# A change to a kernel

A Trainium2 kernel in raw Bass. Each change is traced through the code before it is run; then its result is given, and at the end why.

## The inputs

The reference program's inputs, by name, type and shape:

~~~text
L0_attn_x: float32 [1, 4096, 256]
L0_attn_w_in: float32 [512, 256]
L0_attn_b_in: float32 [512]
L0_attn_A: float32 [256, 64]
L0_attn_Bm: float32 [256, 64]
L0_attn_Cm: float32 [256, 64]
L0_attn_Dv: float32 [256]
L0_attn_w_out: float32 [256, 256]
L0_attn_b_out: float32 [256]
L0_attn_g_norm: float32 [256]
L0_ffn_wg: float32 [256, 8]
L0_ffn_w1: float32 [8, 256, 1024]
L0_ffn_b1: float32 [8, 1024]
L0_ffn_w2: float32 [8, 1024, 256]
L0_ffn_b2: float32 [8, 256]
L1_attn_Wq_down: float32 [256, 1024]
L1_attn_Wk_down: float32 [256, 1024]
L1_attn_Wv_down: float32 [256, 1024]
L1_attn_Wq_up_c: float32 [64, 8]
L1_attn_Wq_up_e: float32 [64, 8]
L1_attn_Wk_up_c: float32 [64, 8]
L1_attn_Wk_up_e: float32 [64, 8]
L1_attn_Wv_up: float32 [64, 16]
L1_attn_Wc: float32 [256, 256]
L1_ffn_input_ids: int32 [2, 128]
L1_ffn_gate_w: float32 [16, 256]
L1_ffn_gate_b: float32 [16]
L1_ffn_w13: float32 [16, 256, 256]
L1_ffn_w2: float32 [16, 256, 128]
L1_ffn_w13_s: float32 [256, 256]
L1_ffn_w2_s: float32 [256, 128]
~~~

## The kernel

This version passes the check below. Parts that the changes do not touch are left out, as marked.

~~~python
from contextlib import ExitStack
import concourse.bass as bass
from concourse import mybir
P = 128
ACT = mybir.ActivationFunctionType
ALU = mybir.AluOpType
AX = mybir.AxisListType
F32 = mybir.dt.float32
BF16 = mybir.dt.bfloat16
U32 = mybir.dt.uint32
F32R = mybir.dt.float32r
T = 4096
D = 256
DH = D // P
TS = 2
TP = T // TS
NS = 64
NT = T // P
NPAIR = TP // P
CH = 512
# ... lines 21 to 26 left out
E_MOE = 8
K_MOE = 2
HID = 1024
CAP = K_MOE * ((T + E_MOE - 1) // E_MOE)
SLOTS = E_MOE * CAP
RMS_EPS = 1e-6
LN_EPS = 1e-5
HIGH, LOW = 0, 1
SPLIT = ((HIGH, HIGH), (LOW, HIGH), (HIGH, LOW))
# ... lines 36 to 38 left out
    def __init__(self, sem, base=0):
        self.sem, self.base, self.n = sem, base, 0
# ... lines 41 to 46 left out
        sb, sem = k.sbuf(ctx), k.stage_sem
        xT = sb("xsT", [P, DH, TP])
# ... lines 49 to 56 left out
        const_ready, squares, meansq, root, scaled = (sem(n) for n in (
            "ones_ready", "squares_ready", "meansq_ready", "root_ready", "scaled_ready"))
        inv_ready, projected, drained, sigmoid, gated = (sem(n) for n in (
            "inv_rms_ready", "xz_ready", "xz_drained", "gate_sigmoid", "gate_done"))
        NC = TP // CH
        ps = k.psum
        block = ctx.enter_context(nc.Block())
        @block.sync
        def _(sp):
            for c in range(NC):
                sp.dma_start(xT[:, :, c * CH:(c + 1) * CH],
                             a["xs_T"].rearrange("(h p) t -> p h t", p=P)[:, :, c * CH:(c + 1) * CH]).then_inc(x_in[c], 16)
                if c == 0:
                    sp.dma_start(g[:, :], a["g_norm"].rearrange("(h p) -> p h", p=P),
                                 allow_slow_non_contiguous=True).then_inc(gb_in, 16)
                    sp.dma_start(b[:, :], a["b_in"].rearrange("(e p) -> p e", p=P),
                                 allow_slow_non_contiguous=True).then_inc(gb_in, 16)
                    sp.dma_start(w[:, :, :], a["w_in_T"].rearrange("(h p) e -> p h e", p=P)).then_inc(w_in, 16)
            sp.wait_ge(k.zeros_ready, 1)
            for e in range(8):
                sp.dma_start(a["inbox"][e * 1024:(e + 1) * 1024, :].rearrange("(s p) c -> p s c", p=P),
                             k.zeros[:, :].unsqueeze(1).to_broadcast([P, 8, D])).then_inc(k.inbox_zeroed, 16)
        @block.gpsimd
        def _(pool):
            pool.memset(k.ident[:, :], 0.0).then_inc(const_ready, 1)
            pool.memset(k.ones[:, :], 1.0).then_inc(const_ready, 1)
            pool.memset(k.eps[:, 0:1], RMS_EPS).then_inc(const_ready, 1)
            pool.memset(k.eps[:, 1:2], LN_EPS).then_inc(const_ready, 1)
            pool.memset(k.zeros[:, :], 0.0).then_inc(k.zeros_ready, 1)
            pool.wait_ge(const_ready, 4)
            pool.affine_select(out=k.ident[:, :], in_=k.ident[:, :], compare_op=ALU.not_equal, fill=1.0,
                               base=0, pattern=[[-1, P]], channel_multiplier=1).then_inc(const_ready, 1)
# ... lines 89 to 160 left out
        block = loc.enter_context(nc.Block())
        @block.sync
        def _(sp):
            for dst, src in ((k.A, a["A"]), (k.B, a["Bm"]), (cm, a["Cm"])):
                sp.dma_start(dst[:, :, :], src.rearrange("(h p) s -> p h s", p=P)).then_inc(ab_in, 16)
            sp.dma_start(k.Dv[:, :], a["Dv"].rearrange("(h p) -> p h", p=P), allow_slow_non_contiguous=True).then_inc(ab_in, 16)
            sp.dma_start(a["x_proj"].rearrange("(h p) t -> p h t", p=P), k.xpT[:, :, WARM:WARM + TP]).then_inc(k.x_saved, 16)
        @block.tensor
        def _(pe):
            pe.wait_ge(ab_in, 64)
            for h in range(DH):
                last = pe.matmul(k.psum[:, 1, 0:NS], k.ones[:, :], cm[:, h, :], start=(h == 0), stop=(h == DH - 1))
            last.then_inc(csum, 1)
        @block.vector
        def _(dve):
            dve.wait_ge(ab_in, 64)
            dve.tensor_copy(k.psum[:, 0, 0:DH * NS].rearrange("p (h s) -> p h s", h=DH), k.A[:, :, :]).then_inc(a_copied, 1)
            dve.wait_ge(csum, 1)
            dve.tensor_copy(k.csum[:, 0, :], k.psum[:, 1, 0:NS]).then_inc(copied, 1)
            dve.tensor_copy(k.csum[:, 1, :], k.psum[:, 1, 0:NS]).then_inc(copied, 1)
# ... lines 181 to 190 left out
        sb, sem = k.sbuf(ctx), k.stage_sem
# ... lines 192 to 201 left out
        ps = k.psum
        ha, A = ps[:, 3:5, :], ps[:, 0, 0:DH * NS].rearrange("p (h s) -> p h s", h=DH)
        block = ctx.enter_context(nc.Block())
# ... lines 205 to 221 left out
            def columns(B):
                return k.xpT[:, :, bass.ds(B * BL, TP)].rearrange("p h (c l) -> p h c l", l=LEN)[:, :, :, 0:BL]
# ... lines 224 to 336 left out
        block = loc.enter_context(nc.Block())
        @block.sync
        def _(sp):
            sp.dma_start(k.xpT[:, :, WARM:WARM + TP], a["x_proj"].rearrange("(h p) t -> p h t", p=P)).then_inc(back, 16)
            sp.wait_ge(back, 16)
# ... lines 342 to 344 left out
        sb, sem = k.sbuf(ctx), k.stage_sem
# ... lines 346 to 353 left out
        block = ctx.enter_context(nc.Block())
# ... lines 355 to 387 left out
        def _(act):
            with act.Fori(0, TP // U) as i:
                for t in range(U):
                    act.wait_ge(u_ready, i * U + t + 1)
                    act.activation(h[:, t % 2, :, :], u[:, t % 2, :, :], ACT.Tanh).then_inc(h_ready, 1)
# ... lines 393 to 397 left out
LNG = 4
class Norm:
    def __init__(self, k):
        self.k, self.turn = k, k.ln_turn
        k.ln_turn += 1
    def stats(self, dve, g):
        k = self.k
        added, aggregated, _, _, _ = k.ln_sems
        for n in range(g * LNG, (g + 1) * LNG):
            dve.bn_stats(k.stats[:, n, :], k.stream[:, n, :]).then_inc(added, 1)
        for n in range(g * LNG, (g + 1) * LNG):
            dve.wait_ge(added, NT * self.turn + n + 1)
            last = dve.bn_aggr(k.moments[:, n, :], k.stats[:, n, :])
        last.then_inc(aggregated, 1)
    def root(self, act, g):
        k = self.k
        _, aggregated, root, _, _ = k.ln_sems
        act.wait_ge(aggregated, NT // LNG * self.turn + g + 1)
        act.activation(k.rstd[:, g * LNG:(g + 1) * LNG], k.moments[:, g * LNG:(g + 1) * LNG, 1], ACT.Sqrt,
                       bias=k.eps[:, 1:2]).then_inc(root, 1)
    def apply(self, dve, g):
        k = self.k
        _, _, root, inv, normed = k.ln_sems
        dve.wait_ge(root, NT // LNG * self.turn + g + 1)
        dve.reciprocal(k.rstd[:, g * LNG:(g + 1) * LNG], k.rstd[:, g * LNG:(g + 1) * LNG]).then_inc(inv, 1)
        dve.wait_ge(inv, NT // LNG * self.turn + g + 1)
        for n in range(g * LNG, (g + 1) * LNG):
            last = dve.tensor_scalar(k.stream[:, n, :], k.stream[:, n, :], k.moments[:, n, 0:1], k.rstd[:, n:n + 1],
                                     ALU.subtract, ALU.mult)
        last.then_inc(normed, 1)
    def wait(self, eng, g):
        eng.wait_ge(self.k.ln_sems[4], NT // LNG * self.turn + g + 1)
NG_LN = NT // LNG
def project_out(nc, k, a):
    norm = Norm(k)
    assert CH == LNG * P
    with ExitStack() as ctx:
        sb, sem = k.sbuf(ctx), k.stage_sem
# ... lines 436 to 440 left out
        loaded, wg_in, z_ready, projected, added = (sem("po_" + n) for n in ("loaded", "wg_in", "z", "proj", "added"))
        x_in = [sem(f"po_x_in{g}") for g in range(NG_LN)]
        turned, copied, l_done, l_copied, scored = (sem("route_" + n) for n in ("turned", "copied", "l_done", "l_copied", "scored"))
        ps = k.psum
        block = ctx.enter_context(nc.Block())
        @block.sync
        def _(sp):
            for g in range(NG_LN):
                rows = slice(g * LNG // 2, (g + 1) * LNG // 2)
                sp.dma_start(k.stream[:, :, :].rearrange("p (i j) c -> p i (j c)", j=2)[:, rows, :],
                             a["x"].rearrange("(i p j) c -> p i (j c)", p=P, j=2)[:, rows, :]).then_inc(x_in[g], 16)
                if g == 0:
                    sp.dma_start(w[:, :, :], a["w_out_T"].rearrange("(h p) e -> p h e", p=P)).then_inc(loaded, 16)
            sp.dma_start(bo[:, :], a["b_out"].rearrange("(o e) -> o e", o=1)).then_inc(loaded, 16)
            sp.dma_start(wg[:, :, :], a["wg"].rearrange("(h p) e -> p h e", p=P)).then_inc(wg_in, 16)
        @block.vector
        def _(dve):
            NC = TP // CH
            for c in range(NC):
                cols = slice(c * CH, (c + 1) * CH)
# ... lines 461 to 495 left out
        def _(pe):
            def turn(g):
                norm.wait(pe, g)
                if g >= 1:
                    pe.wait_ge(copied, DH * g)
                for h in range(DH):
                    for t in range(LNG):
                        last = pe.transpose(ps[:, 4 + h, t * P:(t + 1) * P], k.stream[:, g * LNG + t, h * P:(h + 1) * P], k.ident[:, :])
                    last.then_inc(turned, 1)
# ... lines 505 to 539 left out
        block = loc.enter_context(nc.Block())
        @block.gpsimd
        def _(pool):
            pool.iota(iota_i[:, :], pattern=[[1, 16]], base=0, channel_multiplier=0).then_inc(made, 1)
            pool.memset(k.before[:, :], 1.0).then_inc(tri, 1)
            pool.wait_ge(tri, 1)
            pool.affine_select(out=k.before[:, :], in_=k.before[:, :], compare_op=ALU.is_ge, fill=0.0,
                               base=-1, pattern=[[1, P]], channel_multiplier=-1).then_inc(tri, 1)
        @block.vector
        def _(dve):
            dve.wait_ge(made, 1)
            dve.tensor_copy(k.iota[:, :], iota_i[:, :]).then_inc(made, 1)
def route_tokens(nc, k, a):
    with ExitStack() as ctx:
        sb, sem = k.sbuf(ctx), k.stage_sem
# ... lines 555 to 568 left out
        ps = k.psum
        block = ctx.enter_context(nc.Block())
        @block.tensor
        def _(pe):
            pe.wait_ge(step, 4)
            pe.matmul(ps[:, 6, 0:2 * P], k.before[:, :], pairs[:, :, :, :], start=True, stop=True)
            pe.matmul(ps[:, 5, 0:2 * P], k.ones[:, :], pairs[:, :, :, :], start=True, stop=True).then_inc(prefixed, 1)
        @block.scalar
        def _(act):
            act.wait_ge(gap, 1)
            act.activation(k.gate[:, 1, :], k.gate[:, 0, :], ACT.Exp).then_inc(es, 1)
# ... lines 580 to 634 left out
def experts(nc, k, a):
# ... lines 636 to 641 left out
    with ExitStack() as ctx:
        sb, sem = k.sbuf(ctx), k.stage_sem
# ... lines 644 to 657 left out
        turned, x_high, x_low, hidden, relued, hid_high, hid_low, summed, saved, y_out, y_free = (sem("moe_" + n) for n in (
            "turned", "x_high", "x_low", "hidden", "relued", "hid_high", "hid_low", "summed", "saved", "y_out", "y_free"))
        ps = k.psum
        block = ctx.enter_context(nc.Block())
# ... lines 662 to 687 left out
        def _(pe):
            def transposes(e, q):
# ... lines 690 to 695 left out
                last.then_inc(turned, 1)
            def body(e, more):
                pe.wait_ge(x_low, NQ * e + NQ + 2)
# ... lines 699 to 724 left out
        def _(act):
            act.sem_inc(hid_high, 4)
            def split_w1(e):
                act.wait_ge(w1_in, 16 * e + 16)
                act.activation(w1[:, HIGH, :, :], w1_raw[:, :, :], ACT.Copy).then_inc(w1_high, 1)
            def split_x(e, q):
                h, g = q // (ST // G), q % (ST // G)
                act.wait_ge(turned, NQ * e + q + 1)
                act.activation(xeT[:, HIGH, h, g * CH:(g + 1) * CH], ps[:, q % 2, :], ACT.Copy).then_inc(x_high, 1)
            def body(e, more):
                act.wait_ge(b1_ready, e + 1)
                for m in range(NM):
# ... lines 737 to 740 left out
                    act.activation(hT[:, HIGH, t, c * CH:(c + 1) * CH], ps[:, 2 + m % 4, :], ACT.Relu, bias=b1e[:, t:t + 1]).then_inc(hid_high, 1)
                    if m == 1:
                        act.wait_ge(w2_in, 16 * e + 16)
                        act.activation(w2[:, HIGH, :, :], w2_raw[:, :, :], ACT.Copy).then_inc(w2_high, 1)
# ... lines 745 to 753 left out
        def _(dve):
            dve.sem_inc(x_low, 2)
# ... lines 756 to 758 left out
            def biases(e):
                dve.tensor_copy(b1e[:, :], b1[:, bass.ds(e, 1), :].rearrange("p o t -> p (o t)")).then_inc(b1_ready, 1)
            def split_x(e, q):
                h, g = q // (ST // G), q % (ST // G)
                dve.wait_ge(x_high, NQ * e + q + 1)
                dve.tensor_tensor(xeT[:, LOW, h, g * CH:(g + 1) * CH], ps[:, q % 2, :],
                                  xeT[:, HIGH, h, g * CH:(g + 1) * CH].bitcast(F32), ALU.subtract).then_inc(x_low, 1)
            def body(e, more):
                for m in range(NM):
# ... lines 768 to 770 left out
                    dve.tensor_tensor(hT[:, LOW, t, c * CH:(c + 1) * CH], hid[:, m % 2, :],
                                      hT[:, HIGH, t, c * CH:(c + 1) * CH].bitcast(F32), ALU.subtract).then_inc(hid_low, 1)
# ... lines 773 to 775 left out
                for u in range(NY):
                    dve.wait_ge(summed, NY * e + u + 1)
                    dve.tensor_tensor(ye[:, 2 * u:2 * u + 2, :], ps[:, 6 + u % 2, :].rearrange("p (s d) -> p s d", s=2),
                                      b2[:, bass.ds(e, 1), :].to_broadcast([P, 2, D]), ALU.add).then_inc(saved, 1)
# ... lines 780 to 786 left out
        def _(pool):
            pool.sem_inc(y_free, 1)
            pool.wait_ge(k.inbox_zeroed, 16 * 8)
            for c in range(K_MOE):
                for n in range(NT):
                    pool.indirect_dma_start(out=a["inbox"], out_offset=bass.IndirectOffsetOnAxis(ap=k.put[:, c, n:n + 1], axis=0),
                                            in_=k.stream[:, n, :], in_offset=None,
                                            bounds_check=SLOTS - 1, oob_is_err=False).then_inc(k.scattered, 16)
            def split_w1(e):
                pool.wait_ge(w1_high, e + 1)
                pool.tensor_tensor(w1[:, LOW, :, :], w1_raw[:, :, :], w1[:, HIGH, :, :].bitcast(F32), ALU.subtract).then_inc(w1_low, 1)
            def body(e, more):
                pool.wait_ge(w2_high, e + 1)
                pool.tensor_tensor(w2[:, LOW, :, :], w2_raw[:, :, :], w2[:, HIGH, :, :].bitcast(F32), ALU.subtract).then_inc(w2_low, 1)
                if more:
                    split_w1(e + 1)
                pool.wait_ge(saved, NY * e + NY + 2)
                pool.dma_start(a["outbox"][bass.ds(e * CAP, CAP), :].rearrange("(s p) d -> p s d", p=P), ye[:, :, :]).then_inc(y_out, 16)
                pool.wait_ge(y_out, 16 * e + 16)
# ... lines 806 to 898 stand in the diff
LAT = 64
NCH = T // CH
QT = CH // P
NSPLIT = 3
PAIRS = [(0, 0), (0, 1), (0, 2), (1, 0), (1, 1), (2, 0)]
KROWS = len(PAIRS) * HD
MASKED = -1e30
def fold_weights(k, a, ctx):
    sb, sem = k.sbuf(ctx), k.stage_sem
    down = sb("down_sb", [P, 3, NH // 2, D])
    up = sb("up_sb", [P, 3, 2, HD])
    full = sb("fold_f32", [P, 3, DH, D])
    rot = sb("rot_f32", [P, 2, DH, P])
    zeroed, down_in, up_in, folded, copied, turned, high = (sem("fold_" + n) for n in (
        "zeroed", "down_in", "up_in", "folded", "copied", "turned", "high"))
    low = sem("fold_low")
    def sync(sp):
        for w, src in enumerate((a["wq_down_T"], a["wk_down_T"], a["wv_down_T"])):
            sp.dma_start(down[:, w, :, :], src.rearrange("(m p) c -> p m c", p=P)).then_inc(down_in, 16)
        sp.wait_ge(zeroed, 1)
        for g in range(2):
            rows = slice(g * LAT, (g + 1) * LAT)
            for w, (c, e) in enumerate(((a["wq_up_c"], a["wq_up_e"]), (a["wk_up_c"], a["wk_up_e"]))):
                sp.dma_start(up[rows, w, g, 0:HE], c).then_inc(up_in, 16)
                sp.dma_start(up[rows, w, g, HE:HD], e).then_inc(up_in, 16)
            sp.dma_start(up[rows, 2, g, :], a["wv_up"]).then_inc(up_in, 16)
    def tensor(pe):
        pe.wait_ge(down_in, 48)
        pe.wait_ge(up_in, 160)
        for w in range(3):
            for m in range(NH // 2):
                for c in range(DH):
                    at = c * D + m * 2 * HD
                    last = pe.matmul(k.psum[:, w, at:at + 2 * HD], down[:, w, m, c * P:(c + 1) * P],
                                     up[:, w, :, :].rearrange("p g d -> p (g d)"), start=True, stop=True)
        last.then_inc(folded, 1)
    def zeros(dve):
        dve.memset(up[:, :, :, :], 0.0).then_inc(zeroed, 1)
    def vector(dve):
        dve.wait_ge(folded, 1)
        for w in range(2):
            for c in range(DH):
                dve.tensor_copy(full[:, w, c, :].rearrange("p (r h d) -> p r h d", r=2, h=NH),
                                k.psum[:, w, c * D:(c + 1) * D].rearrange("p (h r d) -> p r h d", h=NH, r=2))
        dve.tensor_copy(full[:, 2, :, :], k.psum[:, 2, :].rearrange("p (c n) -> p c n", c=DH)).then_inc(copied, 1)
        dve.wait_ge(copied, 1)
        for w in range(2):
            for c in range(DH):
                src = full[:, w, c, P:].rearrange("p (i j) -> p i j", j=2)
                dst = rot[:, w, c, :].rearrange("p (i j) -> p i j", j=2)
                dve.tensor_scalar(dst[:, :, 0], src[:, :, 1], -1.0, None, ALU.mult)
                last = dve.tensor_copy(dst[:, :, 1], src[:, :, 0])
        last.then_inc(turned, 1)
    def lows(dve):
        dve.wait_ge(high, 2)
        dve.tensor_tensor(k.wfold[:, LOW, :, :, :], full[:, :, :, :], k.wfold[:, HIGH, :, :, :].bitcast(F32), ALU.subtract).then_inc(low, 1)
        dve.tensor_tensor(k.wrot[:, LOW, :, :, :], rot[:, :, :, :], k.wrot[:, HIGH, :, :, :].bitcast(F32), ALU.subtract).then_inc(low, 1)
    def scalar(act):
        act.wait_ge(copied, 1)
# ... lines 958 to 974 stand in the diff
        projected, high, low = ([sem(f"qkv_{n}{r}") for r in (PLAIN, ROT)] for n in ("projected", "high", "low"))
# ... lines 976 to 984 stand in the diff
                c, w = m // 2, m % 2
                for r in (PLAIN, ROT):
                    sp.wait_ge(low[r], m + 1)
# ... lines 988 to 993 stand in the diff
                for dst, src in ((cos, a["cos_T"]), (sin, a["sin_T"])):
                    sp.dma_start(dst[:, c % 2, :], src[:, c * CH:(c + 1) * CH]).then_inc(t_in[c % 2], 16)
                if c >= 1:
                    store(2 * c - 2)
                    store(2 * c - 1)
            store(NU - 2)
            store(NU - 1)
# ... lines 1001 to 1006 stand in the diff
                for n, (wp, xp) in enumerate(SPLIT):
                    for h in range(DH):
# ... lines 1009 to 1072 stand in the diff
NPH = NH // 2
NSEG = NPH * len(MIDDLE)
SEGMENTS = RISING + (NPH - 2) * MIDDLE + RISING[::-1]
RING_P = 6
WIDE_S = 2
RING_S = 2
S_BANKS = WIDE_S * RING_S
RING_ST = 7 - S_BANKS
SROWS = 3 * HD
MROWS = 2
HALF = CH // 2
def attention_units():
    units = [(n, qc, kt) for n in range(NSEG) for qc in SEGMENTS[n] for kt in range(QT * (qc + 1))]
    rows = [(n, x, i, m) for n in range(NSEG) for x, qc in enumerate(SEGMENTS[n])
            for i in range(QT * qc, QT * qc + QT) for m in range(qc + 1)]
# ... lines 1088 to 1096 left out
def attention_plan():
# ... lines 1098 to 1100 left out
    last_row = {n: r for r, (n, x, i, m) in enumerate(rows)}
# ... lines 1102 to 1104 left out
    st = av = s = turn = 0
# ... lines 1106 to 1109 left out
    def stream(start, j, columns, diag):
# ... lines 1111 to 1113 left out
    while True:
# ... lines 1115 to 1156 left out
        if turn in folded and (item < RING_ST or (item - RING_ST) in consumed):
# ... lines 1158 to 1171 left out
        start, _, kind, x = min((c for c in can if c[0] <= soonest + SOON), key=lambda c: c[1])
        if kind == "ST":
            n, qc, kt = units[x // 2]
            columns = CH - max(0, kt - QT * qc) * P
# ... lines 1176 to 1189 left out
        elif kind == "S":
            r, heads = heads_of_S(x)
            n, _, i, m = rows[r]
            columns = min(CH, (i + 1) * P - m * CH)
# ... lines 1194 to 1206 left out
def attention(nc, k, a):
    units, rows = attention_units()
    plan_pe, plan_act, plan_dve, _ = attention_plan()
    NU = len(units)
# ... lines 1211 to 1226 left out
    with ExitStack() as ctx:
        sb, sem = k.sbuf(ctx), k.stage_sem
# ... lines 1229 to 1250 left out
        ps = k.psum
        block = ctx.enter_context(nc.Block())
        def load_first(eng, dst, w, parts, c):
            cols = slice(2 * CH * c, 2 * CH * (c + 1))
            for j in range(2):
                for r, part in enumerate(parts):
                    at = 64 * j + r * HD
# ... lines 1258 to 1260 left out
        def _(sp):
            def load(p):
# ... lines 1263 to 1265 left out
                for j in range(2):
                    e = 2 * p + j
                    for dst, w, parts in ((q, 0, (HIGH, LOW, HIGH)), (kk, 1, (HIGH, HIGH, LOW))):
                        for r, part in enumerate(parts):
                            at = 64 * j + r * HD
                            sp.dma_start(dst[at:at + HD, b, :].bitcast(F32),
                                         a["qk_rows"][w, part, e].rearrange("r x t -> (r x) t")).then_inc(qk_in[b], 16)
            def maxima(n):
# ... lines 1274 to 1279 left out
                for j in range(2):
                    at = 64 * j + SROWS
# ... lines 1282 to 1285 left out
            for b in range(2):
                for j in range(2):
                    at = 64 * j + SROWS
# ... lines 1289 to 1297 left out
        def _(pool):
# ... lines 1299 to 1311 left out
            def normalize(n):
                p, (qa, qb) = n // 4, SEGMENTS[n]
                at = 32 * (p % 4)
# ... lines 1315 to 1344 left out
        def _(pe):
            pe.wait_ge(consts, 18)
            pe.wait_ge(cleared, 2)
            def scores(s):
# ... lines 1349 to 1360 left out
                for j in heads:
                    at = slice(64 * j, 64 * j + SROWS)
                    last = pe.matmul(ps[:, bank_of_S(s, j), 0:width], q[at, b, i * P:(i + 1) * P], kk[at, b, mm * CH:mm * CH + width],
                                     start=True, stop=not diag)
                if diag:
                    for h in range(2):
                        for j in heads:
                            at = slice(64 * j, 64 * j + 64)
                            last = pe.matmul(ps[:, bank_of_S(s, j), width - P:width], iden[h][at, :], mask[h][at, :], start=False, stop=(h == 1))
                last.then_inc(s_done, 1)
            def scores_T(t):
# ... lines 1372 to 1381 left out
                bank = S_BANKS + at_item % RING_ST
                o = max(0, kt - QT * qc) * P
                diag = kt >= QT * qc
                at = slice(64 * j, 64 * j + SROWS + MROWS)
                last = pe.matmul(ps[:, bank, o:CH], kk[at, b, kt * P:(kt + 1) * P],
                                 q[at, b, qc * CH + o:(qc + 1) * CH], start=True, stop=not diag)
                if diag:
                    at = slice(64 * j, 64 * j + 64)
# ... lines 1390 to 1392 left out
            def values(g):
                pe.wait_ge(taken, slots["ST", 4 * g + 3] + 1)
                for u in (2 * g, 2 * g + 1):
# ... lines 1396 to 1399 left out
                    for j in range(2):
                        for half in range(2):
                            lo = max(0, max(0, kt - QT * qc) * P - HALF * half)
                            if lo < HALF:
                                at = 32 * (2 * j + half)
# ... lines 1405 to 1408 left out
            def turn(n):
                at_item = slots["MTURN", n]
                pe.wait_ge(m_ready, n + 1)
                if at_item >= RING_ST:
                    pe.wait_ge(taken, at_item + 1 - RING_ST)
                pe.transpose(ps[:, S_BANKS + at_item % RING_ST, 0:P], nm[:, n % 2, :].bitcast(F32), k.ident[:, :]).then_inc(st_done, 1)
# ... lines 1415 to 1486 left out
def project_attention(nc, k, a, xT):
    norm = Norm(k)
    PAIRS_LN = LNG // 2
    with ExitStack() as ctx:
        sb, sem = k.sbuf(ctx), k.stage_sem
        wc = sb("wc_sb", [P, DH, D])
        loaded, projected, added = (sem("pa_" + n) for n in ("loaded", "projected", "added"))
        x_turned, high, low = (sem("x3_" + n) for n in ("turned", "high", "low"))
        ps = k.psum
        block = ctx.enter_context(nc.Block())
        @block.sync
        def _(sp):
            sp.dma_start(wc[:, :, :], a["wc"].rearrange("(h p) e -> p h e", p=P)).then_inc(loaded, 16)
        @block.tensor
        def _(pe):
            def turn(g):
                norm.wait(pe, g)
                for i in range(g * PAIRS_LN, (g + 1) * PAIRS_LN):
                    if i >= 2:
                        pe.wait_ge(low, i - 1)
                    for h in range(DH):
                        for j in range(2):
                            at = (h * 2 + j) * P
                            last = pe.transpose(ps[:, 2 + i % 2, at:at + P], k.stream[:, 2 * i + j, h * P:(h + 1) * P], k.ident[:, :])
                    last.then_inc(x_turned, 1)
# ... lines 1512 to 1524 left out
        def _(act):
            def turn(g):
                for i in range(g * PAIRS_LN, (g + 1) * PAIRS_LN):
                    act.wait_ge(x_turned, i + 1)
                    act.activation(xT[:, HIGH, :, i * 2 * P:(i + 1) * 2 * P],
                                   ps[:, 2 + i % 2, :].rearrange("c (h t) -> c h t", h=DH), ACT.Copy).then_inc(high, 1)
            for n in range(NT):
                if n % LNG == 2 and n // LNG >= 1:
                    norm.root(act, n // LNG - 1)
                if n % LNG == 3 and n // LNG >= 2:
                    turn(n // LNG - 2)
            norm.root(act, NG_LN - 1)
            turn(NG_LN - 2)
            turn(NG_LN - 1)
        @block.vector
        def _(dve):
            def turn(g):
                for i in range(g * PAIRS_LN, (g + 1) * PAIRS_LN):
                    dve.wait_ge(high, i + 1)
                    cols = slice(i * 2 * P, (i + 1) * 2 * P)
                    dve.tensor_tensor(xT[:, LOW, :, cols], ps[:, 2 + i % 2, :].rearrange("c (h t) -> c h t", h=DH),
                                      xT[:, HIGH, :, cols].bitcast(F32), ALU.subtract).then_inc(low, 1)
# ... lines 1547 to 1563 left out
INTER = 128
# ... lines 1565 to 1567 left out
        sb, sem = k.sbuf(ctx), k.stage_sem
# ... lines 1569 to 1582 left out
        ps = k.psum
        block = ctx.enter_context(nc.Block())
        @block.sync
        def _(sp):
            sp.dma_start(wg[:, :, :], a["gate_w_T"].rearrange("(h p) e -> p h e", p=P)).then_inc(loaded, 16)
            sp.dma_start(gb[:, :], a["gate_b"].partition_broadcast(P)).then_inc(loaded, 16)
# ... lines 1589 to 1604 left out
        def _(act):
            act.wait_ge(loaded, 32)
            act.activation(wg_part[:, HIGH, :, :], wg[:, :, :], ACT.Copy).then_inc(w_split, 1)
            for c in range(NCH):
                act.wait_ge(l_chunk, c + 1)
                act.activation(logits_T[:, c * CH:(c + 1) * CH], ps[0:NE, c % 4, :], ACT.Copy).then_inc(l_copied, 1)
            act.wait_ge(logits, 1)
            act.activation(scores[:, :, :], ps[:, 4, :].rearrange("p (n e) -> p n e", e=NE), ACT.Sigmoid).then_inc(scored, 1)
# ... lines 1613 to 1639 left out
def swiglu_experts(nc, k, a, xT, out):
    assert QT == LNG
    norm = Norm(k)
    WCOLS = DH * 2 * INTER
    with ExitStack() as ctx:
        sb, sem = k.sbuf(ctx), k.stage_sem
# ... lines 1646 to 1652 left out
        up_done, sig_done, t_done, full, high, low, down_done, added = (sem("sw_" + n) for n in (
            "up", "sig", "t", "full", "high", "low", "down", "added"))
        ps = k.psum
        block = ctx.enter_context(nc.Block())
# ... lines 1657 to 1684 left out
        def _(pe):
            pe.sem_inc(down_done, 2)
            def up(e, b, c):
# ... lines 1688 to 1691 left out
                for half in range(2):
                    for n, (wp, xp) in enumerate(SPLIT):
                        for h in range(DH):
                            at = h * 2 * INTER + half * INTER
# ... lines 1696 to 1711 left out
        def _(act):
# ... lines 1713 to 1721 left out
            def hidden_high(e, b, c):
# ... lines 1723 to 1725 left out
                act.activation(hT[:, c % 2, HIGH, :], hid[:, c % 2, :], ACT.Copy).then_inc(high, 1)
            def first():
                act.wait_ge(w_in, 32)
                act.activation(w_part[:, 0, HIGH, :], w_raw[:, :], ACT.Copy).then_inc(w_high, 1)
# ... lines 1730 to 1742 left out
        def _(pool):
            def weights(e, b):
                pool.wait_ge(w_high, e + 1)
                pool.tensor_tensor(w_part[:, b, LOW, :], w_raw[:, :], w_part[:, b, HIGH, :].bitcast(F32), ALU.subtract).then_inc(w_low, 1)
            pool.sem_inc(w_low, 1)
            weights(0, 0)
            with pool.Fori(0, NE // 2) as i:
                weights(2 * i + 1, 1)
                weights(2 * i + 2, 0)
        @block.vector
        def _(dve):
            dve.sem_inc(full, 2)
            dve.sem_inc(added, 2)
            dve.sem_inc(low, 2)
            def hidden(e, b, c):
                u = NCH * e + c
                dve.wait_ge(sig_done, u + 1)
                dve.tensor_tensor(act_g[:, c % 2, :], ps[:, c % 2, :], sig[:, c % 2, :], ALU.mult).then_inc(t_done, 1)
                dve.wait_ge(low, u + 1)
                dve.wait_ge(t_done, u + 1)
                dve.tensor_tensor(hid[:, c % 2, :], act_g[:, c % 2, :], ps[:, 2 + c % 2, :], ALU.mult).then_inc(full, 1)
            def hidden_low(e, b, c):
                u = NCH * e + c
                dve.wait_ge(high, u + 1)
                dve.tensor_tensor(hT[:, c % 2, LOW, :], hid[:, c % 2, :], hT[:, c % 2, HIGH, :].bitcast(F32), ALU.subtract).then_inc(low, 1)
            def first():
                hidden(0, 0, 0)
                hidden_low(0, 0, 0)
            def step(e, b, c, is_last, final=False):
                if not is_last:
                    hidden(*after(e, b, c))
                dve.wait_ge(down_done, NCH * e + c + 1 + 2)
# ... lines 1775 to 1780 left out
                last.then_inc(added, 1)
                if final:
                    dve.wait_ge(added, NCH * e + c + 1 + 2)
# ... lines 1784 to 1789 left out
def build_program(nc, a, out):
    with ExitStack() as ctx:
        k = Parts()
        k.passing = []
        def stage_sem(name):
            k.passing.append(nc.alloc_semaphore(name=name))
            return k.passing[-1]
        k.stage_sem = stage_sem
        k.sem = lambda name: nc.alloc_semaphore(name=name)
        k.sbuf = lambda c: (lambda name, shape, dt=F32: c.enter_context(nc.sbuf_tensor(name, shape, dt)))
        sb = k.sbuf(ctx)
        k.psum = ctx.enter_context(nc.psum_tensor("psum", [P, 8, CH], F32))
        k.stream = sb("stream", [P, NT, D])
        k.ident = sb("ident", [P, P])
        k.ones = sb("ones", [P, P])
        k.zeros = sb("zeros", [P, D])
        k.eps = sb("eps", [P, 2])
        k.stats = sb("stats", [P, NT, 6])
        k.moments = sb("moments", [P, NT, 2])
        k.rstd = sb("rstd", [P, NT])
        k.ln_sems = [k.sem("ln_" + n) for n in ("stats", "aggregated", "root", "inv", "normed")]
# ... lines 1811 to 1814 left out
        k.before = sb("before", [P, P])
        k.gate = sb("gate", [P, K_MOE, NT])
        k.take = sb("take", [P, K_MOE, NT], U32)
        k.put = sb("put", [P, K_MOE, NT], U32)
        k.take_ready, k.scattered = k.sem("take_ready"), k.sem("scattered")
        build_scan(nc, k, a)
        make_indices(nc, k)
        route_tokens(nc, k, a)
        experts(nc, k, a)
        free_semaphores(nc, k)
        build_attention(nc, k, a, out)
def build_attention(nc, k, a, out):
    with ExitStack() as ctx:
        sb = k.sbuf(ctx)
        a["qk_rows"] = nc.dram_tensor("qk_rows", [2, 2, NH, 2, HE, T], F32).ap()
        a["max_parts"] = nc.dram_tensor("max_parts", [4, 32, P], F32).ap()
        a["o_raw"] = nc.dram_tensor("o_raw", [NSEG, 2, P, HALF], F32).ap()
        a["o_inv"] = nc.dram_tensor("o_inv", [NSEG, 2 * QT * HALF], F32).ap()
        k.v = sb("v_all", [P, NT, NH, HD + 1])
        with ExitStack() as inner:
# ... lines 1835 to 1843 stand in the diff
        project_attention(nc, k, a, xT)
        free_semaphores(nc, k)
        k.comb = sb("comb", [P, NEX, NT])
        weigh_experts(nc, k, a, xT)
        swiglu_experts(nc, k, a, xT, out)
def build_scan(nc, k, a):
    with ExitStack() as scan:
        ss = k.sbuf(scan)
        k.xpT, k.gateT = ss("xpT", [P, DH, XW]), ss("gateT", [P, DH, TP])
        k.Dv = ss("Dv_sb", [P, DH])
        k.bad = ss("bad", [P, 1], mybir.dt.int32)
        k.A, k.B, k.csum = (ss(n, [P, DH, NS]) for n in ("A_sb", "B_sb", "csum_sb"))
        project_in(nc, k, a)
        load_scan_weights(nc, k, a)
# ... lines 1858 to 1868 left out
SCRATCH = {"x_proj": ([D, TP], F32), "max_rows": ([BUFS, NSPLIT * NT, P], BF16), "qk_parts": ([2, NSPLIT, D, T], BF16), "inbox": ([8 * 1024, D], F32), "outbox": ([8 * 1024, D], F32)}
def host_layout(inputs):
# ... lines 1871 to 1874 left out
    return {
        "x": c(x), "xs_T": c(x[::TS].T), "w_in_T": c(n["L0_attn_w_in"].T), "b_in": n["L0_attn_b_in"],
        "g_norm": n["L0_attn_g_norm"], "A": n["L0_attn_A"], "Bm": n["L0_attn_Bm"], "Cm": n["L0_attn_Cm"],
        "Dv": n["L0_attn_Dv"], "w_out_T": c(n["L0_attn_w_out"].T), "b_out": n["L0_attn_b_out"],
        "wg": n["L0_ffn_wg"], "w1": n["L0_ffn_w1"].reshape(E_MOE * D, HID), "w2": n["L0_ffn_w2"].reshape(E_MOE * HID, D),
        "b1_T": c(n["L0_ffn_b1"].reshape(E_MOE * HID // P, P).T), "b2": n["L0_ffn_b2"],
# ... lines 1881 to 1908 left out
~~~

## The check

Each version is built for the chip and then run in the instruction-level simulator with its race detector on. The run must end, and the outputs must be finite and agree with the reference within bounds. A version can fail by a data race, a semaphore race, a deadlock, NaN or inf, wrong values, a read of memory that it has not written, or a refusal by the build. The simulator fills memory that was never written with NaN and refuses most reads of bytes that still belong to an earlier tile.

## Change 1, to the kernel above

~~~diff
--- before.py
+++ after.py
@@ -806,93 +806,6 @@
                 pool.sem_inc(y_free, 1)
             split_w1(0)
             all_experts(pool, body)
-def combine(nc, k, a, xT):
-    R = 8
-    PAIRS_LN = LNG // 2
-    norm = Norm(k)
-    with ExitStack() as ctx:
-        sb, sem = k.sbuf(ctx), k.stage_sem
-        got = sb("got", [P, R, K_MOE, D])
-        fetched = [sem(f"fetched{r}") for r in range(R)]
-        first, added, turned, high, low = (sem("combine_" + n) for n in ("first", "added", "turned", "high", "low"))
-        ps = k.psum
-        def columns(part, i):
-            return xT[:, part, :, i * 2 * P:(i + 1) * 2 * P].rearrange("c h (p j) -> c h j p", j=2)
-        def banks(i, h):
-            return ps[:, 4 + i % 4, h * 2 * P:(h + 1) * 2 * P].rearrange("c (j p) -> c j p", j=2)
-        fold = fold_weights(k, a, ctx)
-        block = ctx.enter_context(nc.Block())
-        @block.sync
-        def _(sp):
-            fold["sync"](sp)
-        @block.gpsimd
-        def _(pool):
-            pool.wait_ge(k.take_ready, 1)
-            for n in range(NT):
-                if n >= R:
-                    pool.wait_ge(added, n - R + 1)
-                for c in range(K_MOE):
-                    pool.indirect_dma_start(out=got[:, n % R, c, :], out_offset=None, in_=a["outbox"],
-                                            in_offset=bass.IndirectOffsetOnAxis(ap=k.take[:, c, n:n + 1], axis=0),
-                                            bounds_check=SLOTS - 1, oob_is_err=True).then_inc(fetched[n % R], 16)
-        @block.tensor
-        def _(pe):
-            fold["tensor"](pe)
-            for i in range(NPAIR):
-                norm.wait(pe, i // PAIRS_LN)
-                if i >= 4:
-                    pe.wait_ge(low, i - 3)
-                for h in range(DH):
-                    for j in range(2):
-                        at = (h * 2 + j) * P
-                        last = pe.transpose(ps[:, 4 + i % 4, at:at + P], k.stream[:, 2 * i + j, h * P:(h + 1) * P], k.ident[:, :])
-                last.then_inc(turned, 1)
-        @block.scalar
-        def _(act):
-            def turn(g):
-                for i in range(g * PAIRS_LN, (g + 1) * PAIRS_LN):
-                    act.wait_ge(turned, i + 1)
-                    for h in range(DH):
-                        last = act.activation(columns(HIGH, i)[:, h], banks(i, h), ACT.Copy)
-                    last.then_inc(high, 1)
-            for g in range(NG_LN):
-                norm.root(act, g)
-                if g >= 1:
-                    turn(g - 1)
-                if g == 3:
-                    fold["scalar"](act)
-            turn(NG_LN - 1)
-        @block.vector
-        def _(dve):
-            fold["zeros"](dve)
-            def turn(g):
-                for i in range(g * PAIRS_LN, (g + 1) * PAIRS_LN):
-                    dve.wait_ge(high, i + 1)
-                    for h in range(DH):
-                        last = dve.tensor_tensor(columns(LOW, i)[:, h], banks(i, h), columns(HIGH, i)[:, h].bitcast(F32), ALU.subtract)
-                    last.then_inc(low, 1)
-            for n in range(NT):
-                if n == 4 * LNG:
-                    fold["vector"](dve)
-                if n == 5 * LNG:
-                    fold["lows"](dve)
-                dve.wait_ge(fetched[n % R], 32 * (n // R + 1))
-                dve.scalar_tensor_tensor(k.stream[:, n, :], got[:, n % R, 0, :], k.gate[:, 0, n:n + 1], k.stream[:, n, :],
-                                         ALU.mult, ALU.add).then_inc(first, 1)
-                dve.wait_ge(first, n + 1)
-                dve.scalar_tensor_tensor(k.stream[:, n, :], got[:, n % R, 1, :], k.gate[:, 1, n:n + 1], k.stream[:, n, :],
-                                         ALU.mult, ALU.add).then_inc(added, 1)
-                if (n + 1) % LNG == 0:
-                    g = n // LNG
-                    dve.wait_ge(added, n + 1)
-                    norm.stats(dve, g)
-                    if g >= 1:
-                        norm.apply(dve, g - 1)
-                    if g >= 2:
-                        turn(g - 2)
-            norm.apply(dve, NG_LN - 1)
-            turn(NG_LN - 2)
-            turn(NG_LN - 1)
 NH = 16
 HD = D // NH
 HE = HD // 2
@@ -958,17 +871,24 @@
         act.activation(k.wfold[:, HIGH, :, :, :], full[:, :, :, :], ACT.Copy).then_inc(high, 1)
         act.wait_ge(turned, 1)
         act.activation(k.wrot[:, HIGH, :, :, :], rot[:, :, :, :], ACT.Copy).then_inc(high, 1)
-    return {"sync": sync, "tensor": tensor, "zeros": zeros, "vector": vector, "lows": lows, "scalar": scalar}
-def project_qkv(nc, k, a, xT):
+    return {"sync": sync, "tensor": tensor, "zeros": zeros, "vector": vector, "lows": lows, "scalar": scalar, "low": low}
+def combine_and_project(nc, k, a):
+    R = 8
     NU = NCH * 2
+    TURN, QKV = 2, 4
     PLAIN, ROT = 0, 1
+    norm = Norm(k)
     with ExitStack() as ctx:
         sb, sem = k.sbuf(ctx), k.stage_sem
+        xT = sb("x2_T", [P, 2, DH, 2 * CH], F32R)
+        got = sb("got", [P, R, K_MOE, D])
         cos = sb("cos_sb", [P, 2, CH])
         sin = sb("sin_sb", [P, 2, CH])
         rest = sb("qk_rope", [P, 2, CH])
         t2 = sb("rope_t2", [P, 2, CH])
         parts = sb("qk_split", [P, 2, 2, 2, CH], F32R)
+        fetched = [sem(f"fetched{r}") for r in range(R)]
+        first, added, turned, x_high, x_low = (sem("combine_" + n) for n in ("first", "added", "turned", "high", "low"))
         t_in = [sem(f"rope_in{b}") for b in (0, 1)]
         t1_ready, t2_ready, rotated, v_done, v_copied = (sem("qkv_" + n) for n in (
             "t1", "t2", "rotated", "v", "v_copied"))
@@ -976,9 +896,17 @@
         v_ones = sem("qkv_v_ones")
         stored = [[sem(f"qkv_stored{r}{b}") for b in (0, 1)] for r in (PLAIN, ROT)]
         ps = k.psum
-        block = ctx.enter_context(nc.Block())
+        def columns(part, i):
+            at = i % 4 * 2 * P
+            return xT[:, part, :, at:at + 2 * P].rearrange("c h (p j) -> c h j p", j=2)
+        def turn_bank(h):
+            return ps[:, 7, h * 2 * P:(h + 1) * 2 * P].rearrange("c (j p) -> c j p", j=2)
         def bank(m, r, rot=0):
             return m % 2 if r == PLAIN else 2 + 2 * (m % 2) + rot
+        def v_bank(n):
+            return ps[:, 6, n % 2 * D:(n % 2 + 1) * D]
+        fold = fold_weights(k, a, ctx)
+        block = ctx.enter_context(nc.Block())
         @block.sync
         def _(sp):
             def store(m):
@@ -988,6 +916,7 @@
                     for s in (HIGH, LOW):
                         sp.dma_start(a["qk_rows"][w, s, :, r, :, c * CH:(c + 1) * CH],
                                      parts[:, r, m % 2, s, :].bitcast(F32)).then_inc(stored[r][m % 2], 16)
+            fold["sync"](sp)
             for c in range(NCH):
                 if c >= 2:
                     sp.wait_ge(t2_ready, 2 * (c - 1))
@@ -1001,6 +930,19 @@
             for r in (PLAIN, ROT):
                 for b in (0, 1):
                     sp.wait_ge(stored[r][b], 32 * NU // 2)
+        @block.gpsimd
+        def _(pool):
+            pool.wait_ge(k.take_ready, 1)
+            for n in range(NT):
+                if n >= R:
+                    pool.wait_ge(added, n - R + 1)
+                for c in range(K_MOE):
+                    pool.indirect_dma_start(out=got[:, n % R, c, :], out_offset=None, in_=a["outbox"],
+                                            in_offset=bass.IndirectOffsetOnAxis(ap=k.take[:, c, n:n + 1], axis=0),
+                                            bounds_check=SLOTS - 1, oob_is_err=True).then_inc(fetched[n % R], 16)
+                if n == R:
+                    pool.memset(k.v[:, :, :, HD:HD + 1], 1.0).then_inc(v_ones, 1)
+            pool.wait_ge(v_ones, 1)
         @block.tensor
         def _(pe):
             def project(out, weights, column, w, cols):
@@ -1009,64 +951,136 @@
                         last = pe.matmul(out, weights[:, wp, w, h, column:column + P], xT[:, xp, h, cols],
                                          start=(n == 0 and h == 0), stop=(n == 2 and h == DH - 1))
                 return last
-            for c in range(NCH):
-                cols = slice(c * CH, (c + 1) * CH)
-                for w in range(2):
-                    m = 2 * c + w
-                    if m >= 2:
-                        pe.wait_ge(low[PLAIN], m - 1)
-                    project(ps[:, bank(m, PLAIN), :], k.wfold, 0, w, cols).then_inc(projected[PLAIN], 1)
-                    if m >= 2:
-                        pe.wait_ge(t2_ready, m - 1)
-                    project(ps[:, bank(m, ROT), :], k.wfold, P, w, cols)
-                    project(ps[:, bank(m, ROT, 1), :], k.wrot, 0, w, cols).then_inc(projected[ROT], 1)
-                    for n in range(m * QT // 2, (m + 1) * QT // 2):
-                        if n >= 2:
-                            pe.wait_ge(v_copied, n - 1)
-                        for i, (wp, xp) in enumerate(SPLIT):
-                            for h in range(DH):
-                                last = pe.matmul(ps[:, 6 + n % 2, 0:D], xT[:, xp, h, n * P:(n + 1) * P], k.wfold[:, wp, 2, h, :],
-                                                 start=(i == 0 and h == 0), stop=(i == 2 and h == DH - 1))
-                        last.then_inc(v_done, 1)
-        @block.gpsimd
-        def _(pool):
-            pool.memset(k.v[:, :, :, HD:HD + 1], 1.0).then_inc(v_ones, 1)
-            pool.wait_ge(v_ones, 1)
-        @block.vector
-        def _(dve):
-            def low_part(m, r):
-                dve.wait_ge(high[r], m + 1)
-                value = ps[:, bank(m, PLAIN), :] if r == PLAIN else rest[:, m % 2, :]
-                dve.tensor_tensor(parts[:, r, m % 2, LOW, :], value, parts[:, r, m % 2, HIGH, :].bitcast(F32), ALU.subtract).then_inc(low[r], 1)
-            for m in range(NU):
-                c = m // 2
+            def turn(i):
+                norm.wait(pe, i // 2)
+                if i >= 1:
+                    pe.wait_ge(x_low, i)
+                for h in range(DH):
+                    for j in range(2):
+                        at = (h * 2 + j) * P
+                        last = pe.transpose(ps[:, 7, at:at + P], k.stream[:, 2 * i + j, h * P:(h + 1) * P], k.ident[:, :])
+                last.then_inc(turned, 1)
+            def plain(m):
+                c, w = m // 2, m % 2
+                pe.wait_ge(x_low, 2 * c + 2)
+                if m >= 2:
+                    pe.wait_ge(low[PLAIN], m - 1)
+                project(ps[:, bank(m, PLAIN), :], k.wfold, 0, w, slice(c % 2 * CH, (c % 2 + 1) * CH)).then_inc(projected[PLAIN], 1)
+            def rotated_and_v(m):
+                c, w = m // 2, m % 2
+                cols = slice(c % 2 * CH, (c % 2 + 1) * CH)
+                if m >= 2:
+                    pe.wait_ge(t2_ready, m - 1)
+                project(ps[:, bank(m, ROT), :], k.wfold, P, w, cols)
+                project(ps[:, bank(m, ROT, 1), :], k.wrot, 0, w, cols).then_inc(projected[ROT], 1)
                 if m >= 1:
-                    low_part(m - 1, ROT)
-                low_part(m, PLAIN)
-                if m % 2 == 0:
-                    dve.wait_ge(t_in[c % 2], 16 * 2 * (c // 2 + 1))
-                dve.wait_ge(projected[ROT], m + 1)
-                dve.tensor_tensor(rest[:, m % 2, :], ps[:, bank(m, ROT), :], cos[:, c % 2, :], ALU.mult).then_inc(t1_ready, 1)
-                dve.tensor_tensor(t2[:, m % 2, :], ps[:, bank(m, ROT, 1), :], sin[:, c % 2, :], ALU.mult).then_inc(t2_ready, 1)
-                dve.wait_ge(t1_ready, m + 1)
-                dve.wait_ge(t2_ready, m + 1)
-                dve.tensor_tensor(rest[:, m % 2, :], rest[:, m % 2, :], t2[:, m % 2, :], ALU.add).then_inc(rotated, 1)
-            low_part(NU - 1, ROT)
+                    pe.wait_ge(v_copied, m)
+                for n in (2 * m, 2 * m + 1):
+                    at = n % (2 * QT) * P
+                    for i, (wp, xp) in enumerate(SPLIT):
+                        for h in range(DH):
+                            last = pe.matmul(v_bank(n), xT[:, xp, h, at:at + P], k.wfold[:, wp, 2, h, :],
+                                             start=(i == 0 and h == 0), stop=(i == 2 and h == DH - 1))
+                last.then_inc(v_done, 1)
+            fold["tensor"](pe)
+            for j in range(TURN, NU + QKV):
+                i, m = j - TURN, j - QKV
+                if m == 0:
+                    pe.wait_ge(fold["low"], 2)
+                if m >= 0:
+                    plain(m)
+                if i < NPAIR:
+                    turn(i)
+                if m >= 0:
+                    rotated_and_v(m)
         @block.scalar
         def _(act):
+            def turn(i):
+                act.wait_ge(turned, i + 1)
+                if i >= 4:
+                    act.wait_ge(v_done, i // 2 * 2 - 2)
+                for h in range(DH):
+                    last = act.activation(columns(HIGH, i)[:, h], turn_bank(h), ACT.Copy)
+                last.then_inc(x_high, 1)
             def high_part(m, r):
                 act.wait_ge(projected[PLAIN] if r == PLAIN else rotated, m + 1)
                 if m >= 2:
                     act.wait_ge(stored[r][m % 2], 32 * (m // 2))
                 value = ps[:, bank(m, PLAIN), :] if r == PLAIN else rest[:, m % 2, :]
                 act.activation(parts[:, r, m % 2, HIGH, :], value, ACT.Copy).then_inc(high[r], 1)
-            for m in range(NU):
-                high_part(m, PLAIN)
-                for n in range(m * QT // 2, (m + 1) * QT // 2):
-                    act.wait_ge(v_done, n + 1)
-                    act.activation(k.v[:, n, :, 0:HD], ps[:, 6 + n % 2, 0:D].rearrange("p (e d) -> p e d", d=HD), ACT.Copy).then_inc(v_copied, 1)
-                    if n % 2 == 0:
-                        high_part(m, ROT)
+            def v_copy(m):
+                act.wait_ge(v_done, m + 1)
+                act.activation(k.v[:, 2 * m:2 * m + 2, :, 0:HD], ps[:, 6, :].rearrange("p (n e d) -> p n e d", n=2, d=HD), ACT.Copy).then_inc(v_copied, 1)
+            for j in range(NU + QKV):
+                i, m = j - TURN, j - QKV
+                if j % 2 == 0 and j >= 2 and j // 2 - 1 < NG_LN:
+                    norm.root(act, j // 2 - 1)
+                if m >= 1:
+                    high_part(m - 1, ROT)
+                if j == 3:
+                    fold["scalar"](act)
+                if m >= 0:
+                    high_part(m, PLAIN)
+                if 0 <= i < NPAIR:
+                    turn(i)
+                if m >= 0:
+                    v_copy(m)
+            high_part(NU - 1, ROT)
+        @block.vector
+        def _(dve):
+            def add(n, c):
+                if c == 0:
+                    dve.wait_ge(fetched[n % R], 32 * (n // R + 1))
+                else:
+                    dve.wait_ge(first, n + 1)
+                dve.scalar_tensor_tensor(k.stream[:, n, :], got[:, n % R, c, :], k.gate[:, c, n:n + 1], k.stream[:, n, :],
+                                         ALU.mult, ALU.add).then_inc(added if c else first, 1)
+            def turn(i):
+                dve.wait_ge(x_high, i + 1)
+                for h in range(DH):
+                    last = dve.tensor_tensor(columns(LOW, i)[:, h], turn_bank(h), columns(HIGH, i)[:, h].bitcast(F32), ALU.subtract)
+                last.then_inc(x_low, 1)
+            def low_part(m, r):
+                dve.wait_ge(high[r], m + 1)
+                value = ps[:, bank(m, PLAIN), :] if r == PLAIN else rest[:, m % 2, :]
+                dve.tensor_tensor(parts[:, r, m % 2, LOW, :], value, parts[:, r, m % 2, HIGH, :].bitcast(F32), ALU.subtract).then_inc(low[r], 1)
+            def rope(m):
+                c = m // 2
+                if m % 2 == 0:
+                    dve.wait_ge(t_in[c % 2], 16 * 2 * (c // 2 + 1))
+                dve.wait_ge(projected[ROT], m + 1)
+                if m >= 2:
+                    dve.wait_ge(low[ROT], m - 1)
+                dve.tensor_tensor(rest[:, m % 2, :], ps[:, bank(m, ROT), :], cos[:, c % 2, :], ALU.mult).then_inc(t1_ready, 1)
+                dve.tensor_tensor(t2[:, m % 2, :], ps[:, bank(m, ROT, 1), :], sin[:, c % 2, :], ALU.mult).then_inc(t2_ready, 1)
+                dve.wait_ge(t1_ready, m + 1)
+                dve.wait_ge(t2_ready, m + 1)
+                dve.tensor_tensor(rest[:, m % 2, :], rest[:, m % 2, :], t2[:, m % 2, :], ALU.add).then_inc(rotated, 1)
+            fold["zeros"](dve)
+            for j in range(NU + QKV):
+                i, m = j - TURN, j - QKV
+                if j % 2 == 0 and j >= 2 and j // 2 - 1 < NG_LN:
+                    norm.apply(dve, j // 2 - 1)
+                if 2 * j < NT:
+                    for c in range(K_MOE):
+                        add(2 * j, c)
+                        add(2 * j + 1, c)
+                if j == 2:
+                    fold["vector"](dve)
+                if m >= 1:
+                    low_part(m - 1, ROT)
+                if m >= 0:
+                    low_part(m, PLAIN)
+                if 0 <= i < NPAIR:
+                    turn(i)
+                if j == 3:
+                    fold["lows"](dve)
+                if m >= 0:
+                    rope(m)
+                if j % 2 and 2 * j < NT:
+                    dve.wait_ge(added, 2 * j + 2)
+                    norm.stats(dve, j // 2)
+            low_part(NU - 1, ROT)
 BUFS = 3
 MIDDLE = ((0, 7), (1, 6), (2, 5), (3, 4))
 RISING = ((0, 1), (2, 3), (4, 5), (6, 7))
@@ -1835,9 +1849,7 @@
             si = k.sbuf(inner)
             k.wfold = si("w_fold", [P, 2, 3, DH, D], F32R)
             k.wrot = si("w_rot", [P, 2, 2, DH, P], F32R)
-            xT = si("x2_T", [P, 2, DH, T], F32R)
-            combine(nc, k, a, xT)
-            project_qkv(nc, k, a, xT)
+            combine_and_project(nc, k, a)
         k.attnT = sb("attn_T", [P, DH, T])
         attention(nc, k, a)
         xT = sb("x3_T", [P, 2, DH, T], F32R)
~~~

### Trace

1. Hunks in order. Hunk 1 removes `combine` with its full-width xT, transposes through banks 4–7 and the `turned/high/low` waits. Hunk 2 adds fold's `low` semaphore to its dict, replaces `project_qkv` by `combine_and_project`, and allocates `x2_T` as [P,2,DH,1024] plus `got` and the combine semaphores. Hunk 3 defines `columns` (slot i%4), `turn_bank` (bank 7) and `v_bank` (halves of bank 6), and calls `fold_weights`. Hunk 4 puts `fold["sync"]` at the head of the SP queue. Hunk 5 adds the Pool gathers, with the `k.v` ones memset at n == 8. Hunk 6 rewrites PE, ACT and DVE as one loop over j with i = j-2, m = j-4. Hunk 7 drops the 4096-column xT and both old calls.

2. Constants: NT = 32, NPAIR = 16, NCH = 8, NU = 16, NG_LN = 8, QT = 4. PE runs j = 2..19; ACT and DVE run j = 0..19. i reaches 15 at j = 17 and m reaches 15 at j = 19, so every pair and unit is covered.

3. xT ring: does a write land on a slot still being read? Pair i goes to columns (i%4)*256. Chunk c reads `c % 2 * CH`, which is pairs 2c and 2c+1. V for m reads `n % (2 * QT) * P` with n = 2m, 2m+1: m=2 gives 512 and 640, which is pair 2. Pair 4 overwrites slot 0, last used by chunk 0 (m = 0, 1). ACT `turn` has `act.wait_ge(v_done, i // 2 * 2 - 2)`: i=4 and i=5 wait for 2, i=6 for 4, i=15 for 12. `v_done` rises once per m, on the last matmul after that m's plain, rotated and V matmuls; the tensor engine page of the Trainium skill says matmuls complete in program order. DVE's LOW write follows `x_high`, hence the same wait. The ring is ordered.

4. Are data present before `plain`? It has `pe.wait_ge(x_low, 2 * c + 2)`: m=0 needs pairs 0,1; m=2 needs 4; m=15 needs 16. DVE raises `x_low` after LOW, which itself waits for HIGH. The odd m of a chunk has the same need, and `rotated_and_v` follows `plain` on the queue.

5. Bank 7 has one buffer now. PE `turn(i)` waits `x_low >= i`; ACT reads after `turned >= i+1`; DVE reads after `x_high >= i+1`, which sits on ACT's second read. The three never overlap, which matters because the Trainium skill's PSUM page makes even two reads on one bank a collision.

6. Bank 6: both halves hold separate groups, run one after the other. The second `start` clears bits, not data, and the first group is already complete, so its sums stay. ACT reads the whole bank after `v_done >= m+1`; PE starts m only after `pe.wait_ge(v_copied, m)`. m=1 waits for 1, m=15 for 15. The view `(n e d)` is 2·16·16 = 512 and the target is `k.v[:, 2m:2m+2, :, 0:HD]`, of matching shape.

7. Banks 0–5 and fold. Fold writes banks 0–2. Could `plain(0)` overwrite bank 0 before DVE copies it? PE waits `fold["low"] >= 2` at m == 0; `lows` waits `high` 2, and ACT raised those after `copied` and fold's `turned`. Both the PSUM copies and the HIGH/LOW weights are therefore finished. Plain bank m%2 is reused after `low[PLAIN] >= m-1`, behind ACT's read and DVE's. Rotated banks 2–5 are reused after `t2_ready >= m-1`; the t1 read precedes t2 on DVE's FIFO queue, and DVE's `t1_ready` wait is not on PE's path. Is that enough for t1? The Vector page says a next op does not start until the pipe empties, except when not held. DVE runs t1 then t2 over equal shapes on a strict FIFO, and PE's write follows t2's completion, so t1's reads precede it.

8. `rest` slot: `rope(m)` overwrites the slot of m-2. It waits `low[ROT] >= m-1`, and that increment follows ACT's read and DVE's. DVE's own `low_part(m-1, ROT)` sits earlier in the same trip, so the wait is met. `parts` HIGH waits for `stored` 32*(m//2), which is two DMAs per unit, and LOW waits for HIGH.

9. Combine. `add(n,0)` waits for fetched 32*(n//8+1), the full count of both gathers, so c=1 data have landed too. `add(n,1)` waits `first >= n+1`; the order 2j, 2j+1 keeps both counts in tile order. Pool refills slot n%8 after `added >= n-7`, meaning tile n-8 is done. The new Pool memset touches only column HD of `k.v`, disjoint from ACT's 0:HD, and `pool.wait_ge(v_ones, 1)` closes it.

10. Norm. Stats for g = j//2 run at odd j: j=1 waits added 4 and covers tiles 0–3; j=15 waits 32 and covers 28–31. Apply g = j//2-1 runs at even j: j=2 gives 0, j=16 gives 7, and j=18 is excluded. ACT's root uses the same condition. PE pair i waits group i//2, whose tiles hold 2i and 2i+1. `Norm(k)` is still created once.

11. Cycles at start-up. j=2: ACT root(0) needs stats(0) from DVE j=1; DVE applies; PE turns pair 0 after fold's matmuls; DVE's `vector` needs `folded`, which needs the DMAs after `zeroed`, DVE's first instruction. j=3: ACT fold scalar needs `copied` and fold's `turned` from DVE j=2, then turn(1); DVE turn(1), then lows. j=4: PE needs low 2, x_low 2; then turn(2) needs apply(1), where ACT's root(1) precedes high(0,PLAIN) and uses stats(1) from DVE j=3. DVE's low(0,PLAIN) and turn(2) need only ACT's items of that trip, and rope(0) then meets PE's rotated(0). Nothing loops back.

12. A middle trip, j=12, m=8, i=10. PE plain(8) needs x_low 10 (pair 9, j=11) and low[PLAIN] 7 (j=10). turn(10) needs apply(5), from DVE's start of j=12, and x_low 10. rotated(8) needs t2_ready 7 and v_copied 8 (ACT j=11). ACT high(7,ROT) needs rope(7) from j=11 and stored[ROT][1] 96, from store(5), whose low[ROT] 6 came at j=10. high(8,PLAIN) needs store(6): SP's c=4 entry wait is t2_ready 6, and store(5)'s ROT before it is out. ACT turn(10) needs v_done 8, from m=7. DVE adds tiles 24, 25, whose gathers need added 18. All come from earlier trips or from earlier in this trip's chain.

13. Last trip: j=19 does m=15; then high(15,ROT) and low(15,ROT), and SP's store(15) and 256-count waits. No instruction waits for a unit past 15.

14. Space: xT shrinks from 64 KiB to 16 while fold's roughly 32, got 16, rope tables 16 and parts 16 coexist. With stream 32, `v_all` about 34 and folded weights 16, the sum is near 180 KiB plus small tensors, against about 208. Removed names `combine`, `project_qkv` have no printed caller left; `fold`, `x_low` and `low` lists do not collide. Pool touches no PSUM; VectorE's new ops take at most one PSUM input.

15. Weighing: nothing found fails. The riskiest new access is ACT's overwrite of an xT slot four pairs later, closed by `act.wait_ge(v_done, i // 2 * 2 - 2)`; next is the single bank 7, closed by `pe.wait_ge(x_low, i)`. Forecast: the version should pass, with remaining doubt in the length of the cross-engine chain.

Verdict before the run: it passes the check (chance of passing: 88 in 100).

### Result

The version passed the check. It also gave the right result on a Trainium2 chip.

## Why change 1 passed

A near version failed with a data race:

~~~text
PsumBankConflict: PSUM bank conflict (core 0): Activation READ(psum) and the earlier PE WRITE(psum) both use PSUM bank 6, partitions 0-31, and nothing orders them: the earlier instruction is PE instruction #4135 and engine Activation is only synchronized with PE instructions through #4129.
Prior Instruction I-6539 :  PE Matmult out=[dt.float32@psum_set+3328:[[4096, 128], [1, 256]]] in=[dt.float32r@w_fold_set+1280:[[3072, 128], [1, 256]], dt.float32r@x2_T_set+3200:[[4096, 128], [1, 128]]] start_tensor_calc=False stop_tensor_calc=True tile_size=(128, 128) tile_position=(0, 0)  update:S[qkv_v]++1
[cut]
~~~

From that version to this one:

~~~diff
--- before.py
+++ after.py
@@ -974,7 +974,7 @@
                 project(ps[:, bank(m, ROT), :], k.wfold, P, w, cols)
                 project(ps[:, bank(m, ROT, 1), :], k.wrot, 0, w, cols).then_inc(projected[ROT], 1)
-                for n in range(m * QT // 2, (m + 1) * QT // 2):
-                    if n >= 2:
-                        pe.wait_ge(v_copied, n - 1)
+                if m >= 1:
+                    pe.wait_ge(v_copied, m)
+                for n in (2 * m, 2 * m + 1):
                     at = n % (2 * QT) * P
                     for i, (wp, xp) in enumerate(SPLIT):
@@ -982,5 +982,5 @@
                             last = pe.matmul(v_bank(n), xT[:, xp, h, at:at + P], k.wfold[:, wp, 2, h, :],
                                              start=(i == 0 and h == 0), stop=(i == 2 and h == DH - 1))
-                    last.then_inc(v_done, 1)
+                last.then_inc(v_done, 1)
             fold["tensor"](pe)
             for j in range(TURN, NU + QKV):
@@ -999,5 +999,5 @@
                 act.wait_ge(turned, i + 1)
                 if i >= 4:
-                    act.wait_ge(v_done, QT * (i // 2 - 1))
+                    act.wait_ge(v_done, i // 2 * 2 - 2)
                 for h in range(DH):
                     last = act.activation(columns(HIGH, i)[:, h], turn_bank(h), ACT.Copy)
@@ -1009,7 +1009,7 @@
                 value = ps[:, bank(m, PLAIN), :] if r == PLAIN else rest[:, m % 2, :]
                 act.activation(parts[:, r, m % 2, HIGH, :], value, ACT.Copy).then_inc(high[r], 1)
-            def v_copy(n):
-                act.wait_ge(v_done, n + 1)
-                act.activation(k.v[:, n, :, 0:HD], v_bank(n).rearrange("p (e d) -> p e d", d=HD), ACT.Copy).then_inc(v_copied, 1)
+            def v_copy(m):
+                act.wait_ge(v_done, m + 1)
+                act.activation(k.v[:, 2 * m:2 * m + 2, :, 0:HD], ps[:, 6, :].rearrange("p (n e d) -> p n e d", n=2, d=HD), ACT.Copy).then_inc(v_copied, 1)
             for j in range(NU + QKV):
                 i, m = j - TURN, j - QKV
@@ -1025,6 +1025,5 @@
                     turn(i)
                 if m >= 0:
-                    v_copy(2 * m)
-                    v_copy(2 * m + 1)
+                    v_copy(m)
             high_part(NU - 1, ROT)
         @block.vector
~~~

The easiest place to break is PSUM bank 6. `v_bank(n)` puts an even and an odd tile in its two halves. Different columns do not help: the Trainium skill's PSUM page says any two engines on one bank and quadrant at once collide.

The near version raised `v_done` after every tile, and `v_copy(n)` waited `n + 1`, so ACT could read the even half while PE wrote the odd one. Its `if n >= 2` wait let tile 1 start with no copy done.

The message fits. Offset 3328 is 6·512 + 256, the odd half of bank 6; x2_T offset 3200 is LOW (2048) plus h = 1 (1024) plus 128, a tile with n % 8 = 1. A tile takes six matmuls, so #4135 ends the odd tile and #4129 ends the even one, exactly as far as ACT was synchronized. ACT's instruction is not printed; it is likely `v_copy` of the even tile.

Here `last.then_inc(v_done, 1)` stands outside the tile loop, so ACT waits for both tiles and copies the whole bank at once. `pe.wait_ge(v_copied, m)` keeps PE out until that copy ends. The wait in `turn(i)` was rescaled to match: `i // 2 * 2 - 2` units replaces `QT * (i // 2 - 1)` tiles.

The trace in hindsight. The forecast was right. Step 6 decided it: one `v_done` per unit, ACT's read of the whole bank after `v_done >= m+1`, and PE held by `v_copied`. Its reason about `start` concerns sums; the two waits are what exclude the bank conflict.

Recounted: `v_done` waits 2, 2, 4 and 12 for i = 4, 5, 6 and 15; `stored` reaches 96 and 256 where stated; the listed space is about 178 KiB.

Step 15 ranked the xT ring and bank 7 as riskiest, although the near version failed in bank 6. The simulator run settles step 15's doubt about a deadlock in the chain for this version; the separate chip run gave the right result. Step 14's total leaves small tensors uncounted, and its search for callers covers printed lines.

To carry over. When a change packs two tiles into halves of one PSUM bank, check that the reader's semaphore counts the whole bank's writes and that the writer waits for the whole bank's read. Also recount every other wait on a semaphore whose unit changed.
